# A change to a kernel

A Trainium2 kernel in Tile for eight cores. Each change is traced through the code before it is run; then its result is given, and at the end why.

## The inputs

From the reference program:

~~~python
kernel_name = 'mk_seq_preln_d1_jaxref_r4_5f5f25'
~~~

The reference program's inputs, by name, type and shape, before any split over the cores:

~~~text
L0_attn_x: bfloat16 [4, 512, 512]
L0_attn_W_in: bfloat16 [2048, 512]
L0_attn_conv_w: bfloat16 [1024, 1, 4]
L0_attn_conv_b: bfloat16 [1024]
L0_attn_W_out: bfloat16 [512, 1024]
L0_attn_W_mlp1: bfloat16 [2048, 512]
L0_attn_W_mlp2: bfloat16 [512, 2048]
L0_ffn_gate_w: bfloat16 [16, 512]
L0_ffn_gate_b: bfloat16 [16]
L0_ffn_w1: bfloat16 [16, 352, 512]
L0_ffn_b1: bfloat16 [16, 352]
L0_ffn_w2: bfloat16 [16, 512, 352]
L0_ffn_b2: bfloat16 [16, 512]
L0_ffn_w3: bfloat16 [16, 352, 512]
L0_ffn_b3: bfloat16 [16, 352]
L0_ffn_ws1: bfloat16 [704, 512]
L0_ffn_bs1: bfloat16 [704]
L0_ffn_ws2: bfloat16 [512, 704]
L0_ffn_bs2: bfloat16 [512]
L0_ffn_ws3: bfloat16 [704, 512]
L0_ffn_bs3: bfloat16 [704]
~~~

## The kernel

This version passes the check below.

~~~python
from contextlib import ExitStack
import ml_dtypes
import numpy as np
import concourse.bass as bass
from concourse import mybir
from concourse.kernels.custom_comms.operand import DstId, remote_transfer
from concourse.libnrt import PhysicalAddress, get_dma_mask_from_physical, logical_to_physical_core_id
BF = mybir.dt.bfloat16
F32 = mybir.dt.float32
I32 = mybir.dt.int32
AF = mybir.ActivationFunctionType
ALU = mybir.AluOpType
ACT = mybir.EngineType.Activation
DVE = mybir.EngineType.DVE
PE = mybir.EngineType.PE
POOL = mybir.EngineType.Pool
SP = mybir.EngineType.SP
P = 128
D = 512
T = 256
E = 16
H = 352
HS = 704
EPS = 1e-5
SLOTS = 6 * T
TABW = P + T + 2 * E + 4 + P + 1
PAD = 32
FIX = 8
def input_shard_spec():
    return {}
def kernel(tc, ins, outs):
    nc = tc.nc
    x_in = ins["L0_attn_x"][:].rearrange("b t d -> (b t) d")
    w_in = ins["L0_attn_W_in"]
    conv_w = ins["L0_attn_conv_w"]
    conv_b = ins["L0_attn_conv_b"]
    w_out = ins["L0_attn_W_out"]
    w_m1 = ins["L0_attn_W_mlp1"]
    w_m2 = ins["L0_attn_W_mlp2"]
    w1f = ins["L0_ffn_w1"][:].rearrange("e h d -> (e h) d")
    w3f = ins["L0_ffn_w3"][:].rearrange("e h d -> (e h) d")
    w2f = ins["L0_ffn_w2"][:].rearrange("e d h -> (e d) h")
    out = outs[0]
    ident_d = nc.inline_tensor(np.eye(P).astype(ml_dtypes.bfloat16), name="ident_tab")
    tab = np.zeros((P, TABW), np.float32)
    tab[:, 0:P] = np.triu(np.ones((P, P)))
    tab[:, P : P + T] = np.arange(1, T + 1)[None, :]
    tab[0:E, P + T : P + T + E] = np.triu(np.ones((E, E)), 1)
    tab[0:E, P + T + E : P + T + 2 * E] = np.eye(E)
    c0 = P + T + 2 * E
    for e in range(FIX, E):
        tab[e, c0 + (e - FIX) // 2] = 1.0
        tab[e, c0 + 4 + P] = (e - FIX) // 2
        for p in range(96):
            if p % E >= FIX and (p % E) // 2 == e // 2:
                tab[e, c0 + 4 + p] = 1.0
    place = np.zeros((P, 6), np.float32)
    place[:, 1] = np.arange(P) + 1
    for p in range(96):
        if p % E >= FIX:
            place[p, 0:2] = 2, p - p % E + FIX + p % 2 + 1
            place[p, 2:] = (np.arange(4) - (p % E - FIX) // 2) / 8
    place_d = nc.inline_tensor(place, name="place_tab")
    tab_d = nc.inline_tensor(tab.astype(ml_dtypes.bfloat16), name="route_tab")
    mask_d = nc.inline_tensor(
        np.repeat((np.arange(8) % 2).astype(np.float32)[:, None], 4, axis=1), name="halo_tab"
    )
    pid = nc.scalar.partition_id()
    with ExitStack() as st:
        const = st.enter_context(tc.sbuf_pool(name="const", bufs=1))
        wa = st.enter_context(tc.sbuf_pool(name="wa", bufs=1))
        we = st.enter_context(tc.sbuf_pool(name="we", bufs=2))
        act = st.enter_context(tc.sbuf_pool(name="act", bufs=1))
        work = st.enter_context(tc.sbuf_pool(name="work", bufs=3))
        ps_acc = st.enter_context(tc.psum_pool(name="ps_acc", bufs=2))
        ps_mm = st.enter_context(tc.psum_pool(name="ps_mm", bufs=1))
        xt = act.tile([P, 2, D], BF, name="xt", tag="xt")
        xv = x_in[bass.ds(pid * T, T), :].rearrange("(n p) d -> p n d", p=P)
        nc.scalar.dma_start(out=xt[:, 0, :], in_=xv[:, 0, :])
        xh = act.tile([4, D], BF, name="xh", tag="xh")
        nc.scalar.dma_start(out=xh[:], in_=x_in[bass.ds((pid // 2) * 512 + 252, 4), :])
        nc.scalar.dma_start(out=xt[:, 1, :], in_=xv[:, 1, :])
        hm = const.tile([4, 1], F32, name="hm")
        nc.scalar.dma_start(out=hm[:], in_=mask_d[bass.ds(pid, 1), :].rearrange("o p -> p o"))
        ident = const.tile([P, P], BF, name="ident")
        nc.gpsimd.dma_start(out=ident[:], in_=ident_d[:, :])
        banks = [ps_mm.tile([P, 512], F32, name=f"bank{i}") for i in range(6)]
        eps = const.tile([P, 1], F32, name="eps")
        nc.vector.memset(eps[:], EPS)
        warm = const.tile([P, 1], F32, name="warm")
        nc.scalar.activation(warm[:], eps[:], AF.Sqrt)
        idle = act.tile([P, 512], BF, name="idle", tag="sq")
        nc.vector.memset(idle[:], 0.0)
        for b in banks:
            nc.vector.memset(b[:], 0.0)
        for _ in range(18):
            nc.tensor.matmul(banks[0][:], idle[:, 0:P], idle[:], start=True, stop=True)
        silu = [act.tile([P, T], BF, name=f"silu{i}") for i in range(3)]
        for b in silu:
            nc.gpsimd.memset(b[:], 0.0)
        turn = [0]
        def bank():
            turn[0] += 1
            return banks[turn[0] % 6]
        def wtile(name, cols, rows):
            return wa.tile([P, cols, rows], BF, name=name, tag=name)
        wi = wtile("wi", 16, 512)
        for hf in range(2):
            for z in range(2):
                r0 = z * 1024 + hf * 512
                b0 = hf * 8 + z * 4
                nc.sync.dma_start_transpose(out=wi[:, b0 : b0 + 4, :], in_=w_in[r0 : r0 + 512, :])
        woT = wtile("woT", 8, 512)
        nc.sync.dma_start_transpose(out=woT[:], in_=w_out[:, :])
        m1T = wtile("m1T", 4, 2048)
        nc.sync.dma_start_transpose(out=m1T[:], in_=w_m1[:, :])
        m2T = wtile("m2T", 16, 512)
        nc.sync.dma_start_transpose(out=m2T[:], in_=w_m2[:, :])
        s1T = wtile("s1T", 4, HS)
        nc.sync.dma_start_transpose(out=s1T[:], in_=ins["L0_ffn_ws1"][:, :])
        s3T = wtile("s3T", 4, HS)
        nc.sync.dma_start_transpose(out=s3T[:], in_=ins["L0_ffn_ws3"][:, :])
        s2T = wtile("s2T", 6, 512)
        nc.sync.dma_start_transpose(out=s2T[:, 0:5, :], in_=ins["L0_ffn_ws2"][:, 0:640])
        nc.sync.dma_start_transpose(out=s2T[:, 5:6, :], in_=ins["L0_ffn_ws2"][:, 576:704])
        w1h, w3h, w2h = (ins[f"L0_ffn_w{i}"][:].tensor for i in (1, 3, 2))
        def buffers(e0):
            pool, tags = (wa, ("wi", "m1T", "woT")) if e0 == 8 else (we, ("w1T", "w3T", "w2T"))
            w1t = pool.tile([P, 4, 4 * H + PAD], BF, name=f"w1T{e0}", tag=tags[0])
            w3t = pool.tile([P, 4, 4 * H + PAD], BF, name=f"w3T{e0}", tag=tags[1])
            w2t = pool.tile([P, 3, 4 * D], BF, name=f"w2T{e0}", tag=tags[2])
            return w1t, w3t, w2t
        def load_four(e0):
            w1t, w3t, w2t = buffers(e0)
            for t, wf in ((w1t, w1f), (w3t, w3f)):
                nc.sync.dma_start_transpose(out=t[:, :, 0 : 4 * H], in_=wf[e0 * H : (e0 + 4) * H, :])
                nc.gpsimd.memset(t[:, :, 4 * H :], 0.0)
            nc.sync.dma_start_transpose(
                out=w2t[:], in_=bass.AP(w2h, e0 * D * H, [[H, 4 * D], [1, 3 * P]])
            )
            return [(w1t, w3t, w2t, j) for j in range(4)]
        def load_pairs(e0, pairs):
            w1t, w3t, w2t = buffers(e0)
            for j, g in zip((0, 2), pairs):
                lead = PAD if j == 0 else 0
                c0 = PAD + j * H
                for t, wh in ((w1t, w1h), (w3t, w3h)):
                    rows = bass.AP(wh, (FIX * H - lead) * D, [[2 * H * D, 4], [D, 2 * H + lead], [1, D]])
                    nc.sync.dma_start_transpose(
                        out=t[:, :, c0 - lead : c0 + 2 * H],
                        in_=rows[bass.ds(g, 1)].rearrange("o r d -> (o r) d"),
                    )
                rows = bass.AP(w2h, FIX * D * H - PAD, [[2 * D * H, 4], [H, 2 * D], [1, 3 * P]])
                nc.sync.dma_start_transpose(
                    out=w2t[:, :, j * D : (j + 2) * D],
                    in_=rows[bass.ds(g, 1)].rearrange("o r h -> (o r) h"),
                )
            return [(w1t, w3t, w2t, j) for j in range(4)]
        mv = act.tile([P, 3, 2], F32, name="mv")
        st6 = act.tile([P, 3, 6], F32, name="st6")
        nc.vector.memset(mv[:], 1.0)
        rows = const.tile([P, P], BF, name="rows")
        nc.vector.memset(rows[:], 0.0)
        minus_half = const.tile([P, 1], F32, name="minus_half")
        nc.vector.memset(minus_half[:], -0.5)
        sa = act.tile([P, 3], F32, name="sa")
        sb = act.tile([P, 3], F32, name="sb")
        sc = act.tile([P, 3], F32, name="sc")
        r1 = act.tile([P, 3], F32, name="r1")
        def stats(c, src, parts):
            nc.vector.bn_stats(out=st6[0:parts, c, :], in_=src)
            nc.vector.bn_aggr(out=mv[0:parts, c, :], in_=st6[0:parts, c, :])
        def roots(cs):
            nc.scalar.activation(sb[:, cs], mv[:, cs, 1], AF.Sqrt)
            nc.scalar.activation(sa[:, cs], mv[:, cs, 1], AF.Sqrt, bias=eps[:])
        def scales(cs):
            nc.vector.scalar_tensor_tensor(
                out=sc[:, cs], in0=sa[:, cs], scalar=float(1e-12 / np.sqrt(D)), in1=sb[:, cs],
                op0=ALU.mult, op1=ALU.max,
            )
            nc.vector.reciprocal(sc[:, cs], sc[:, cs])
        def flip(dst, src, kparts=P):
            bv = bank()[:].bitcast(BF)
            tp = bv[:, 0:512].rearrange("p (k t) -> p k t", k=4)
            for k in range(4):
                nc.tensor.transpose(
                    tp[:, k, 0:kparts], src[0:kparts, k * P : (k + 1) * P], ident[0:kparts, 0:kparts]
                )
            nc.vector.tensor_copy(dst, tp[:, :, 0:kparts])
        hT = act.tile([P, 4, T + 4], BF, name="hT", tag="hT")
        def first_h(n):
            h = work.tile([P, D], BF, name="h", tag="a1")
            nc.vector.tensor_scalar(
                out=h[:], in0=xt[:, n, :], scalar1=mv[:, 2 * n, 0:1], scalar2=sc[:, 2 * n : 2 * n + 1],
                op0=ALU.subtract, op1=ALU.mult,
            )
            return h
        rows_c = const.tile([8, P], BF, name="rows_c")
        nc.scalar.dma_start(out=rows_c[:], in_=conv_b[:].rearrange("(i p) -> i p", p=P))
        cwb = const.tile([P, 8, 4], BF, name="cwb")
        nc.scalar.dma_start(out=cwb[:], in_=conv_w[:].rearrange("(i p) o k -> p i (o k)", p=P))
        cw = const.tile([P, 8, 4], F32, name="cw")
        biasC = const.tile([P, 8], F32, name="biasC")
        hh = act.tile([4, D], BF, name="hh", tag="hh")
        with tc.manual_schedule(engines={DVE, ACT, PE}):
            stats(0, xt[:, 0, :], P)
            stats(1, xh[:], 4)
            roots(slice(0, 2))
            stats(2, xt[:, 1, :], P)
            scales(slice(0, 2))
            nc.vector.tensor_tensor(out=sc[0:4, 1:2], in0=sc[0:4, 1:2], in1=hm[:], op=ALU.mult)
            h0 = first_h(0)
            nc.vector.tensor_scalar(
                out=hh[:], in0=xh[:], scalar1=mv[0:4, 1, 0:1], scalar2=sc[0:4, 1:2],
                op0=ALU.subtract, op1=ALU.mult,
            )
            flip(hT[:, :, 4 : 4 + P], h0)
            flip(hT[:, :, 0:4], hh, 4)
            roots(slice(2, 3))
            nc.scalar.activation(warm[:], sa[:, 2:3], AF.Silu)
            nc.vector.tensor_copy(cw[:], cwb[:])
            bv = bank()[:].bitcast(BF)
            nc.tensor.transpose(bv[:, 0:8], rows_c[:], ident[0:8, 0:8])
            nc.vector.tensor_copy(biasC[:], bv[:, 0:8])
        scales(slice(2, 3))
        flip(hT[:, :, 4 + P : 4 + T], first_h(1))
        for bi, b in enumerate((ins["L0_ffn_b1"], ins["L0_ffn_b3"])):
            for i in range(3):
                r0 = bi * 48 + i * E
                hi, lo = min((i + 1) * P, H), max(i * P - PAD, 0)
                nc.gpsimd.dma_start(out=rows[r0 : r0 + FIX, 0 : hi - i * P], in_=b[0:FIX, i * P : hi])
                nc.gpsimd.dma_start(
                    out=rows[r0 + FIX : r0 + E, lo - i * P + PAD :], in_=b[FIX:E, lo : (i + 1) * P - PAD]
                )
        for bi, b in enumerate((ins["L0_ffn_bs1"], ins["L0_ffn_bs3"])):
            r0 = 96 + bi * 6
            nc.gpsimd.dma_start(
                out=rows[r0 : r0 + 5, :], in_=b[0:640].rearrange("(i p) -> i p", p=P)
            )
            nc.gpsimd.dma_start(
                out=rows[r0 + 5 : r0 + 6, :], in_=b[576:704].rearrange("(i p) -> i p", p=P)
            )
        gw = const.tile([E, D], BF, name="gw")
        nc.gpsimd.dma_start(out=gw[:], in_=ins["L0_ffn_gate_w"][:, :])
        gbb = const.tile([P, E], BF, name="gbb")
        nc.gpsimd.dma_start(
            out=gbb[:], in_=ins["L0_ffn_gate_b"][:].rearrange("(o e) -> o e", o=1).broadcast_to([P, E])
        )
        b2e = const.tile([E + 1, D], BF, name="b2e")
        nc.gpsimd.dma_start(out=b2e[0:E, :], in_=ins["L0_ffn_b2"][:, :])
        nc.gpsimd.dma_start(
            out=b2e[E : E + 1, :], in_=ins["L0_ffn_bs2"][:].rearrange("(o d) -> o d", o=1)
        )
        rt = const.tile([P, TABW], BF, name="rt")
        nc.gpsimd.dma_start(out=rt[:], in_=tab_d[:, :])
        tri, iota1, tab16 = rt[:, 0:P], rt[:, P : P + T], rt[0:E, P + T : P + T + 2 * E]
        c0 = P + T + 2 * E
        in_pair, same_pair, pair_no = rt[0:E, c0 : c0 + 4], rt[0:E, c0 + 4 : c0 + 4 + P], rt[0:E, c0 + 4 + P :]
        place_t = const.tile([P, 6], F32, name="place_t")
        nc.gpsimd.dma_start(out=place_t[:], in_=place_d[:, :])
        keep = const.tile([P, 2], F32, name="keep")
        nc.vector.memset(keep[:], 1.0)
        nc.vector.memset(keep[96:P, 0:1], 0.0)
        nc.vector.memset(keep[0:32, 1:2], 0.0)
        ones = const.tile([P, P], BF, name="ones")
        nc.vector.memset(ones[:], 1.0)
        biasT = const.tile([P, P], F32, name="biasT")
        y0 = act.tile([P, 2, D], F32, name="y0", tag="ya")
        sx = act.tile([P, 8, T], BF, name="sx", tag="sxg")
        g = act.tile([P, 8, T], BF, name="g")
        diag = act.tile([P, 32, P], BF, name="diag", tag="diag")
        def taps(i):
            for j in range(4):
                nc.vector.tensor_scalar(
                    out=diag[:, i * 4 + j, :], in0=ident[:], scalar1=cw[:, i, j : j + 1], scalar2=None,
                    op0=ALU.mult,
                )
        def xpart(i, n):
            pm = bank()
            for ii in range(2):
                c0 = ((i + ii) % 4) * P
                b0 = (i // 4) * 8
                for k in range(4):
                    nc.tensor.matmul(
                        pm[:, ii * 256 : ii * 256 + P + 4], wi[:, b0 + k, c0 : c0 + P],
                        hT[:, k, n * P : n * P + P + 4], start=(k == 0), stop=(k == 3),
                    )
            xs = work.tile([P, 2, P + 4], BF, name="xs", tag="xs")
            src = pm[:].rearrange("p (a t) -> p a t", a=2)[:, :, 0 : P + 4]
            if n == 0:
                nc.scalar.activation(xs[:], src, AF.Copy)
            else:
                nc.vector.tensor_copy(xs[:], src)
            return xs
        def conv(hf, n, xss):
            pc = bank()
            for ii in range(4):
                i = hf * 4 + ii
                for j in range(4):
                    nc.tensor.matmul(
                        pc[:, ii * P : (ii + 1) * P], diag[:, i * 4 + j, :],
                        xss[ii // 2][:, ii % 2, 1 + j : 1 + j + P], start=(j == 0), stop=(j == 3),
                    )
                nc.scalar.activation(
                    sx[:, i, n * P : (n + 1) * P], pc[:, ii * P : (ii + 1) * P], AF.Silu,
                    bias=biasC[:, i : i + 1],
                )
        def zpart(hf, n):
            pm = bank()
            for ii in range(4):
                for k in range(4):
                    nc.tensor.matmul(
                        pm[:, ii * P : (ii + 1) * P], wi[:, hf * 8 + 4 + k, ii * P : (ii + 1) * P],
                        hT[:, k, 4 + n * P : 4 + (n + 1) * P], start=(k == 0), stop=(k == 3),
                    )
            sz = work.tile([P, 4, P], BF, name="sz", tag="a1")
            nc.scalar.activation(sz[:].rearrange("p a t -> p (a t)"), pm[:], AF.Silu)
            return sz
        def gate(hf, n, sz):
            tok = slice(n * P, (n + 1) * P)
            nc.vector.tensor_tensor(
                out=g[:, hf * 4 : hf * 4 + 4, tok], in0=sx[:, hf * 4 : hf * 4 + 4, tok], in1=sz[:], op=ALU.mult
            )
        def win(n):
            for hf in range(2):
                xss = []
                for i in range(0, 4, 2):
                    if n == 0:
                        taps(4 * hf + i)
                        taps(4 * hf + i + 1)
                    xss.append(xpart(4 * hf + i, n))
                sz = zpart(hf, n)
                conv(hf, n, xss)
                gate(hf, n, sz)
        nb = act.tile([P, 2], F32, name="nb")
        x2 = act.tile([P, 2, D], F32, name="x2")
        ss2 = act.tile([P, 2], F32, name="ss2")
        h2T = act.tile([P, 4, T], BF, name="h2T", tag="h2T")
        def wout(n):
            pa = ps_acc.tile([P, 512], F32, name="pa", tag="acc")
            for k in range(8):
                nc.tensor.matmul(
                    pa[:], g[:, k, n * P : (n + 1) * P], woT[:, k, :], start=(k == 0), stop=(k == 7)
                )
            nc.vector.tensor_tensor(out=x2[:, n, :], in0=pa[:], in1=y0[:, n, :], op=ALU.add)
            sq = act.tile([P, D], BF, name="sq", tag="sq")
            nc.scalar.activation(sq[:], x2[:, n, :], AF.Square, accum_out=ss2[:, n : n + 1])
            s1 = ss2[:, n : n + 1]
            nc.vector.tensor_scalar_max(s1, s1, 1e-24)
            nc.gpsimd.tensor_tensor(out=s1, in0=s1, in1=minus_half[:], op=ALU.pow)
            h = work.tile([P, D], BF, name="h", tag="a1")
            nc.vector.tensor_scalar(
                out=h[:], in0=x2[:, n, :], scalar1=s1, scalar2=float(np.sqrt(D)),
                op0=ALU.mult, op1=ALU.mult,
            )
            nc.vector.tensor_tensor(out=x2[:, n, :], in0=x2[:, n, :], in1=xt[:, n, :], op=ALU.add)
            return h
        r = act.tile([P, 16, T], BF, name="r", tag="diag")
        def mlp1(n):
            for i in range(0, 16, 4):
                pm = bank()
                for ii in range(4):
                    c0 = (i + ii) * P
                    for k in range(4):
                        nc.tensor.matmul(
                            pm[:, ii * P : (ii + 1) * P], m1T[:, k, c0 : c0 + P],
                            h2T[:, k, n * P : (n + 1) * P], start=(k == 0), stop=(k == 3),
                        )
                rv = r[:, i : i + 4, n * P : (n + 1) * P]
                pv = pm[:].rearrange("p (a t) -> p a t", a=4)
                if (i // 4) % 2 == 0 or n == 0:
                    nc.scalar.activation(rv, pv, AF.Relu)
                else:
                    nc.vector.tensor_scalar_max(rv, pv, 0.0)
        xo = act.tile([P, 2, D], F32, name="xo", tag="ya")
        xn = act.tile([P, 2, D], BF, name="xn", tag="hT")
        st2 = act.tile([P, 2, 6], F32, name="st2")
        mv2 = act.tile([P, 2, 2], F32, name="mv2")
        r2 = act.tile([P, 2], F32, name="r2")
        def mlp2(n, mid=None):
            pa = ps_acc.tile([P, 512], F32, name="pa", tag="acc")
            for k in range(16):
                if k == 13 and mid:
                    mid()
                nc.tensor.matmul(
                    pa[:], r[:, k, n * P : (n + 1) * P], m2T[:, k, :],
                    start=(k == 0), stop=(k == 15),
                )
            nc.vector.tensor_tensor(out=xo[:, n, :], in0=pa[:], in1=x2[:, n, :], op=ALU.add)
            nc.vector.bn_stats(out=st2[:, n, :], in_=xo[:, n, :])
            nc.vector.bn_aggr(out=mv2[:, n, :], in_=st2[:, n, :])
            s1 = r2[:, n : n + 1]
            nc.vector.tensor_scalar_add(s1, mv2[:, n, 1:2], EPS)
            nc.gpsimd.tensor_tensor(out=s1, in0=s1, in1=minus_half[:], op=ALU.pow)
            nc.vector.tensor_scalar(
                out=xn[:, n, :], in0=xo[:, n, :], scalar1=mv2[:, n, 0:1], scalar2=s1,
                op0=ALU.subtract, op1=ALU.mult,
            )
        win(0)
        nc.vector.reciprocal(r1[:], sa[:])
        nc.vector.scalar_tensor_tensor(
            out=nb[:], in0=mv[:, 0:3:2, 0], scalar=-1.0, in1=r1[:, 0:3:2], op0=ALU.mult, op1=ALU.mult
        )
        for n in range(2):
            nc.scalar.activation(
                y0[:, n, :], xt[:, n, :], AF.Identity, bias=nb[:, n : n + 1], scale=r1[:, 2 * n : 2 * n + 1]
            )
        h0 = wout(0)
        win(1)
        flip(h2T[:, :, 0:P], h0)
        mlp1(0)
        h1 = wout(1)
        mlp2(0, lambda: flip(h2T[:, :, P:T], h1))
        gwT = const.tile([P, 4, E], BF, name="gwT")
        flip(gwT[:], gw, E)
        bv = bank()[:].bitcast(BF)
        nc.tensor.transpose(bv[:, 0:P], rows[:], ident[:])
        nc.vector.tensor_copy(biasT[:], bv[:, 0:P])
        gb = const.tile([P, E], F32, name="gb")
        nc.vector.tensor_copy(gb[:], gbb[:])
        mlp1(1)
        xnT = act.tile([P, 4, T], BF, name="xnT", tag="h2T")
        flip(xnT[:, :, 0:P], xn[:, 0, :])
        mlp2(1)
        cext = act.tile([P, 2, E + 1], F32, name="cext")
        nc.vector.memset(cext[:], 1.0)
        cbf = act.tile([P, 2, E + 1], BF, name="cbf")
        cT = act.tile([E + 1, T], BF, name="cT", tag="sq")
        msk = act.tile([P, 2, E], BF, name="msk")
        q = act.tile([P, 2, E], F32, name="q")
        cnt = act.tile([E, 1], BF, name="cnt")
        cntp = act.tile([E, 4], BF, name="cntp")
        ni = act.tile([1, 2 * E], I32, name="ni")
        ex = act.tile([P, 2, E], F32, name="ex")
        bi = act.tile([P, 2, E], F32, name="bi")
        m8 = act.tile([P, 2, 8], F32, name="m8")
        nm = act.tile([P, 2], F32, name="nm")
        sm = act.tile([P, 2], F32, name="sm")
        pg = bank()
        def logits(n):
            for k in range(4):
                nc.tensor.matmul(
                    pg[:, n * E : (n + 1) * E], xnT[:, k, n * P : (n + 1) * P], gwT[:, k, :],
                    start=(k == 0), stop=(k == 3),
                )
        def router():
            pv = pg[:, 0 : 2 * E].rearrange("p (n e) -> p n e", n=2)
            nc.vector.reduce_max(nm[:], pv, axis=mybir.AxisListType.X)
            nc.vector.tensor_scalar_mul(nm[:], nm[:], -1.0)
            yield
            for n in range(2):
                nc.scalar.activation(
                    ex[:, n, :], pv[:, n, :], AF.Exp, bias=nm[:, n : n + 1], accum_out=sm[:, n : n + 1]
                )
            yield
            nc.vector.reciprocal(sm[:], sm[:])
            for n in range(2):
                nc.vector.scalar_tensor_tensor(
                    out=bi[:, n, :], in0=ex[:, n, :], scalar=sm[:, n : n + 1], in1=gb[:],
                    op0=ALU.mult, op1=ALU.add,
                )
            for n in range(2):
                nc.vector.max(m8[:, n, :], bi[:, n, :])
            for n in range(2):
                nc.vector.tensor_scalar(
                    out=msk[:, n, :], in0=bi[:, n, :], scalar1=m8[:, n, 5:6], scalar2=None, op0=ALU.is_ge
                )
        def weights():
            for n in range(2):
                nc.vector.scalar_tensor_tensor(
                    out=cext[:, n, 0:E], in0=ex[:, n, :], scalar=sm[:, n : n + 1], in1=msk[:, n, :],
                    op0=ALU.mult, op1=ALU.mult,
                )
            nc.vector.tensor_copy(cbf[:], cext[:])
        def positions(mid):
            pq = bank()
            nc.tensor.matmul(pq[0:E, 64:65], msk[:, 0, :], ones[:, 0:1], start=True, stop=False)
            nc.tensor.matmul(pq[0:E, 64:65], msk[:, 1, :], ones[:, 0:1], start=False, stop=True)
            nc.vector.tensor_copy(cnt[:], pq[0:E, 64:65])
            mid()
            nc.vector.tensor_scalar(
                out=cntp[:], in0=in_pair, scalar1=pq[0:E, 64:65], scalar2=None, op0=ALU.mult
            )
            nc.tensor.matmul(pq[:, 0:E], tri, msk[:, 0, :], start=True, stop=True)
            nc.tensor.matmul(pq[:, E : 2 * E], tri, msk[:, 1, :], start=True, stop=False)
            nc.tensor.matmul(pq[:, E : 2 * E], ones[:], msk[:, 0, :], start=False, stop=True)
            nc.tensor.matmul(pq[0:1, 128 : 128 + 2 * E], cnt[:], tab16, start=True, stop=True)
            nc.tensor.matmul(pq[:, 192:196], ones[0:E, :], cntp[:], start=True, stop=True)
            nc.tensor.matmul(pq[:, 196:197], same_pair, cnt[:], start=True, stop=True)
            nc.vector.tensor_tensor(
                out=q[:], in0=pq[:, 0 : 2 * E].rearrange("p (n e) -> p n e", n=2), in1=msk[:], op=ALU.mult
            )
            nc.vector.tensor_scalar_max(ni[0:1, E : 2 * E], pq[0:1, 128 + E : 128 + 2 * E], 1.0)
            nc.vector.tensor_scalar_min(ni[0:1, 0:E], pq[0:1, 128 : 128 + E], float(SLOTS))
            return pq
        gs = act.tile([P, 6, T], BF, name="gs", tag="sxg")
        SOFF = (0, 128, 256, 384, 512, 576)
        def shared1_mm(i, n, pm, wj):
            wt = (s1T, s3T)[wj]
            for ii in range(2):
                o = SOFF[i + ii]
                c0 = wj * 256 + ii * P
                for k in range(4):
                    nc.tensor.matmul(
                        pm[:, c0 : c0 + P], wt[:, k, o : o + P],
                        xnT[:, k, n * P : (n + 1) * P], start=(k == 0), stop=(k == 3),
                    )
        def shared1_silu(i, n, pm, ii):
            nc.scalar.activation(
                gs[:, i + ii, n * P : (n + 1) * P], pm[:, ii * P : (ii + 1) * P], AF.Silu,
                bias=biasT[:, 96 + i + ii : 97 + i + ii],
            )
        def shared1_mul(i, n, pm, ii):
            gv = gs[:, i + ii, n * P : (n + 1) * P]
            nc.vector.scalar_tensor_tensor(
                out=gv, in0=pm[:, 256 + ii * P : 384 + ii * P],
                scalar=biasT[:, 102 + i + ii : 103 + i + ii], in1=gv, op0=ALU.add, op1=ALU.mult,
            )
        def shared1(i, n, dve=True):
            pm = bank()
            for wj in range(2):
                shared1_mm(i, n, pm, wj)
            for ii in range(2):
                shared1_silu(i, n, pm, ii)
            if dve:
                for ii in range(2):
                    shared1_mul(i, n, pm, ii)
            return pm
        acc = []
        def shared2(n, ks):
            if ks[0] == 0:
                acc.append(ps_acc.tile([P, 512], F32, name="pa", tag="acc"))
            for k in ks:
                r0 = 64 if k == 5 else 0
                nc.tensor.matmul(
                    acc[n][:], gs[r0:, k, n * P : (n + 1) * P], s2T[r0:, k, :], start=(k == 0), stop=False
                )
        def bias2(n):
            nc.tensor.matmul(acc[n][:], cT[:, n * P : (n + 1) * P], b2e[:], start=False, stop=False)
        experts = load_four(0) + load_four(4)
        yo = act.tile([P, 2, D], BF, name="yo", tag="xt")
        ypk_t = wa.tile([P, 4, SLOTS + T], BF, name="ypk", tag="m2T")
        ypk = [ypk_t[:, 2 * i : 2 * i + 2] for i in range(2)]
        pcw = act.tile([P, 2, SLOTS + T], BF, name="pcw", tag="diag")
        def widths(eng, e0, two):
            regs = [eng.alloc_register(f"cnt_{eng.engine.name}_{e0 + j}") for j in range(4)]
            eng.load(regs, (ni if e0 < FIX else ns)[0:1, E + e0 : E + e0 + 4])
            eng.move_shape([eng.shape_register(e0 + j) for j in range(4)], [[(1, rg)] for rg in regs])
            if two:
                eng.move_shape(
                    [eng.shape_register(E + e0 + j) for j in range(4)], [[(1, rg), (T, 2)] for rg in regs]
                )
        def dy(eng, ap, e):
            return ap.shape_from_register(eng.shape_register(e))
        def onehot(e):
            pe = work.tile([P, 2, T], BF, name="pe", tag="a1")
            for n in range(2):
                qe = (q[:, n] if e < FIX else qcs[:, n])[:, e : e + 1]
                nc.vector.tensor_scalar(
                    out=pe[:, n, :], in0=iota1, scalar1=qe, scalar2=None, op0=ALU.is_equal
                )
            return pe
        off = []
        load4 = act.tile([P, 5], F32, name="load4")
        ahead = act.tile([P, 4], F32, name="ahead")
        pos = act.tile([P, 1], F32, name="pos")
        perm = act.tile([P, P], BF, name="perm")
        later = act.tile([E, E], BF, name="later")
        ns = act.tile([1, 3 * E], I32, name="ns")
        qbf = act.tile([P, 2, E], BF, name="qbf")
        qT = act.tile([E, T], BF, name="qT", tag="xh")
        qcs = act.tile([P, 4, E], F32, name="qcs")
        biasS = act.tile([P, P], F32, name="biasS", tag="hh")
        def ranks():
            nc.vector.tensor_copy(load4[:], pq[:, 192:197])
            nc.vector.scalar_tensor_tensor(
                out=ahead[:], in0=load4[:, 0:4], scalar=load4[:, 4:5], in1=place_t[:, 2:6],
                op0=ALU.subtract, op1=ALU.is_gt, accum_out=pos[:],
            )
            nc.vector.tensor_scalar(
                out=pos[:], in0=pos[:], scalar1=place_t[:, 0:1], scalar2=place_t[:, 1:2],
                op0=ALU.mult, op1=ALU.add,
            )
            nc.vector.tensor_scalar(
                out=perm[:], in0=iota1[:, 0:P], scalar1=pos[:], scalar2=None, op0=ALU.is_equal
            )
            nc.vector.tensor_scalar(
                out=later[:], in0=iota1[0:E, 0:E], scalar1=pos[0:E, :], scalar2=None, op0=ALU.is_gt
            )
        def sorted_row():
            b = bank()
            nc.tensor.matmul(b[0:1, 0:E], cnt[:], later[:], start=True, stop=True)
            nc.tensor.matmul(b[0:1, E : 2 * E], cnt[:], perm[0:E, 0:E], start=True, stop=True)
            nc.tensor.matmul(b[0:1, 2 * E : 3 * E], pair_no, perm[0:E, 0:E], start=True, stop=True)
            nc.vector.tensor_scalar_min(ns[0:1, 2 * E :], b[0:1, 2 * E : 3 * E], 3.0)
            nc.vector.tensor_scalar_min(ns[0:1, 0:E], b[0:1, 0:E], float(SLOTS))
            nc.vector.tensor_scalar_max(ns[0:1, E : 2 * E], b[0:1, E : 2 * E], 1.0)
        def sorted_flip():
            bv = bank()[:].bitcast(BF)
            for n in range(2):
                nc.tensor.transpose(bv[0 : E + 1, n * P : (n + 1) * P], cbf[:, n, :], ident[:])
                nc.tensor.transpose(bv[0:E, T + n * P : T + (n + 1) * P], qbf[:, n, :], ident[:])
            nc.vector.tensor_copy(cT[:], bv[0 : E + 1, 0:T])
            nc.vector.tensor_copy(qT[:], bv[0:E, T : 2 * T])
        def sorted_columns():
            b = bank()
            for m, t in enumerate((qT, cT)):
                for n in range(2):
                    c0 = (2 * m + n) * E
                    nc.tensor.matmul(
                        b[:, c0 : c0 + E], t[0:E, n * P : (n + 1) * P], perm[0:E, 0:E], start=True, stop=True
                    )
            nc.tensor.matmul(b[:, P : 2 * P], rows[:], perm[:], start=True, stop=True)
            nc.vector.tensor_copy(qcs[:].rearrange("p a e -> p (a e)"), b[:, 0 : 4 * E])
            nc.vector.tensor_copy(biasS[:], b[:, P : 2 * P])
        def pack_weights(e, at):
            for n in range(2):
                qe = (q[:, n] if e < FIX else qcs[:, n])[:, e : e + 1]
                ce = (cext[:, n] if e < FIX else qcs[:, 2 + n])[:, e : e + 1]
                nc.gpsimd.tensor_scalar(
                    out=pcw[:, n, bass.ds(at, T)], in0=iota1, scalar1=qe, scalar2=ce,
                    op0=ALU.is_equal, op1=ALU.mult,
                )
        def gather(e, pe):
            xg = work.tile([P, 4, T], BF, name="xg", tag="xg")
            for kk in range(2):
                pm = bank()
                for k2 in range(2):
                    k = kk * 2 + k2
                    for n in range(2):
                        nc.tensor.matmul(
                            dy(nc.tensor, pm[:, k2 * T : (k2 + 1) * T], e), xn[:, n, k * P : (k + 1) * P],
                            dy(nc.tensor, pe[:, n, :], e), start=(n == 0), stop=(n == 1),
                        )
                nc.scalar.activation(
                    dy(nc.scalar, xg[:, kk * 2 : kk * 2 + 2, :].rearrange("p a t -> p (a t)"), E + e),
                    dy(nc.scalar, pm[:], E + e), AF.Copy,
                )
            return xg
        def hidden(e, xg):
            w1T, w3T, _, j = experts[e]
            ge = work.tile([P, 3, T], BF, name="ge", tag="ge")
            bias = biasT if e < FIX else biasS
            for i in range(3):
                o = i * P
                c1, c3 = i * 16 + e, 48 + i * 16 + e
                pm = bank()
                for wj, wt in enumerate((w1T, w3T)):
                    for k in range(4):
                        nc.tensor.matmul(
                            dy(nc.tensor, pm[:, wj * T : (wj + 1) * T], e),
                            wt[:, k, j * H + o : j * H + o + P],
                            dy(nc.tensor, xg[:, k, :], e), start=(k == 0), stop=(k == 3),
                        )
                s = silu[i]
                nc.scalar.activation(
                    dy(nc.scalar, s[:], e), dy(nc.scalar, pm[:, 0:T], e), AF.Silu,
                    bias=bias[:, c1 : c1 + 1],
                    scale=keep[:, 0:1] if i == 2 and e < FIX else keep[:, 1:2] if i == 0 and e >= FIX else 1.0,
                )
                nc.vector.scalar_tensor_tensor(
                    out=ge[:, i, :], in0=pm[:, T : 2 * T], scalar=bias[:, c3 : c3 + 1],
                    in1=s[:], op0=ALU.add, op1=ALU.mult,
                )
            return ge
        def second(e, ge):
            _, _, w2T, j = experts[e]
            for kk in range(2):
                pm = bank()
                for k2 in range(2):
                    c0 = j * D + (kk * 2 + k2) * P
                    for i in range(3):
                        nc.tensor.matmul(
                            dy(nc.tensor, pm[:, k2 * T : (k2 + 1) * T], e), w2T[:, i, c0 : c0 + P],
                            dy(nc.tensor, ge[:, i, :], e), start=(i == 0), stop=(i == 2),
                        )
                dst = ypk[kk][:, :, bass.ds(off[e], T)]
                src = pm[:].rearrange("p (a t) -> p a t", a=2)
                if kk == 0 and e >= E - 4:
                    nc.vector.tensor_copy(dst, src)
                else:
                    nc.scalar.activation(dst, src, AF.Copy)
        def lift_weights(j, bv, c0):
            for n in range(2):
                nc.tensor.transpose(
                    bv[:, c0 + n * P : c0 + (n + 1) * P], pcw[:, n, j * P : (j + 1) * P], ident[:]
                )
        def lift_rows(j, bv, c0):
            for k in range(4):
                nc.tensor.transpose(
                    bv[:, c0 + k * P : c0 + (k + 1) * P], ypk[k // 2][:, k % 2, j * P : (j + 1) * P], ident[:]
                )
        def lift(j, on_act):
            bv = bank()[:].bitcast(BF)
            so = work.tile([P, 6 * P], BF, name="so", tag="so")
            lift_weights(j, bv, 512)
            lift_rows(j, bv, 0)
            if on_act:
                nc.scalar.activation(so[:], bv[:, 0 : 6 * P], AF.Copy)
            else:
                nc.vector.tensor_copy(so[:], bv[:, 0 : 6 * P])
            return so[:, 512:768], so[:, 0:512]
        def scatter(so, n, final):
            wts, rows_ = so
            nc.tensor.matmul(acc[n][:], wts[:, n * P : (n + 1) * P], rows_, start=False, stop=final)
        def regs(e0):
            widths(nc.tensor, e0, False)
            widths(nc.scalar, e0, True)
            off.extend(
                nc.values_load_multi_w_load_instructions(
                    (ni if e0 < FIX else ns)[0:1, e0 : e0 + 4], engines=(DVE, ACT), min_val=0, max_val=SLOTS,
                    skip_runtime_bounds_check_because="offsets are clamped to [0, SLOTS] where they are computed",
                )[1]
            )
        pes, xgs, ges = [], [], []
        lifted = 0
        waiting = []
        lw = None
        def last_weights(j0):
            bv = bank()[:].bitcast(BF)
            m = SLOTS // P - j0
            lw = work.tile([P, 3 * T], BF, name="lw", tag="xg")
            for i in range(m):
                lift_weights(j0 + i, bv, i * T)
            nc.vector.tensor_copy(lw[:, 0 : m * T], bv[:, 0 : m * T])
            return lw
        def step(e, mid=None):
            nonlocal lifted, lw
            spread = SLOTS // 4 * max(0, (e - 1 - FIX) // 2)
            upto = max(0, SLOTS - T * (E + 1 - e), spread) // P
            if e < E - 1:
                upto = min(upto, lifted + 2)
            if e % 4 == 2 and e + 2 < E:
                regs(e + 2)
            if e + 1 < E:
                xgs.append(gather(e + 1, pes[e + 1]))
            for so in waiting:
                for n in range(2):
                    scatter(so, n, False)
            if e < E - 1:
                ges.append(hidden(e, xgs[e]))
            if mid:
                mid()
            sos = [lift(j, e + 3 >= E and (j - lifted) % 2 == 0) for j in range(lifted, upto)]
            lifted = upto
            if e >= 1:
                second(e - 1, ges[e - 1])
            if e == E - 2:
                ges.append(hidden(e + 1, xgs[e + 1]))
            if e == E - 3:
                lw = last_weights(9)
            if e == E - 1:
                second(e, ges[e])
            waiting[:] = sos
            if e + 3 < E:
                pes.append(onehot(e + 3))
        order = ExitStack()
        order.enter_context(tc.manual_schedule(engines={PE, ACT, DVE, POOL}))
        logits(0)
        pa0 = shared1(0, 0, dve=False)
        pb0 = shared1(2, 0, dve=False)
        for ii in range(2):
            shared1_mul(0, 0, pa0, ii)
        pc0 = bank()
        shared1_mm(4, 0, pc0, 0)
        flip(xnT[:, :, P:T], xn[:, 1, :])
        shared1_mm(4, 0, pc0, 1)
        logits(1)
        shared1_mul(2, 0, pb0, 0)
        parts = router()
        next(parts)
        shared1_mul(2, 0, pb0, 1)
        next(parts)
        next(parts, None)
        pa1 = bank()
        for wj in range(2):
            shared1_mm(0, 1, pa1, wj)
        pb1 = bank()
        for wj in range(2):
            shared1_mm(2, 1, pb1, wj)
        for ii in range(2):
            shared1_silu(4, 0, pc0, ii)
        for ii in range(2):
            shared1_silu(0, 1, pa1, ii)
        pq = positions(lambda: shared2(0, range(0, 2)))
        for ii in range(2):
            shared1_silu(2, 1, pb1, ii)
        pes.append(onehot(0))
        for ii in range(2):
            shared1_mul(4, 0, pc0, ii)
        pes.append(onehot(1))
        weights()
        nc.vector.tensor_copy(qbf[:], q[:])
        shared2(0, range(2, 4))
        regs(0)
        xgs.append(gather(0, pes[0]))
        for ii in range(2):
            shared1_mul(0, 1, pa1, ii)
        for ii in range(2):
            shared1_mul(2, 1, pb1, ii)
        ranks()
        pes.append(onehot(2))
        step(0)
        sorted_row()
        sorted_flip()
        pairs = nc.values_load_multi_w_load_instructions(
            ns[0:1, 2 * E + FIX : 3 * E : 2], engines=(SP,), min_val=0, max_val=3,
            skip_runtime_bounds_check_because="pair numbers are below 4 where they are computed",
        )[1]
        experts += load_pairs(8, pairs[0:2]) + load_pairs(12, pairs[2:4])
        every_t = wa.tile([P, 2, 8, D], BF, name="every", tag="wi")
        every = [every_t[:, n] for n in range(2)]
        def pack_four(e0):
            poff = nc.values_load_multi_w_load_instructions(
                (ni if e0 < FIX else ns)[0:1, e0 : e0 + 4], engines=(POOL,), min_val=0, max_val=SLOTS,
                skip_runtime_bounds_check_because="offsets are clamped to [0, SLOTS] where they are computed",
            )[1]
            for j in range(4):
                pack_weights(e0 + j, poff[j])
        pack_four(0)
        pack_four(4)
        step(1)
        sorted_columns()
        pack_four(8)
        pack_four(12)
        shared2(0, range(4, 6))
        step(2)
        step(3, lambda: shared1(4, 1))
        shared2(1, range(0, 3))
        step(4)
        shared2(1, range(3, 6))
        step(5)
        bias2(0)
        bias2(1)
        for e in range(6, E - 1):
            step(e)
        of = out[:].rearrange("b t d -> (b t) d").rearrange("(r n p) d -> p r n d", r=8, p=P)
        nc.gpsimd.memset(every_t[:].rearrange("p n r d -> p (n r d)").bitcast(F32), 0.0)
        with tc.collective(
            replica_groups=[list(range(8))], shared_outs=[every_t[:]], sems=2
        ) as cc:
            step(E - 1)
            for so in waiting:
                for n in range(2):
                    scatter(so, n, False)
            sos = []
            for i, j in enumerate(range(lifted, SLOTS // P)):
                bv = bank()[:].bitcast(BF)
                lift_rows(j, bv, 0)
                so = work.tile([P, 512], BF, name="so", tag="so")
                if i == 1:
                    nc.scalar.activation(so[:], bv[:, 0:512], AF.Copy)
                else:
                    nc.vector.tensor_copy(so[:], bv[:, 0:512])
                sos.append((lw[:, i * T : (i + 1) * T], so[:]))
            for n in range(2):
                for i, so in enumerate(sos):
                    scatter(so, n, i == len(sos) - 1)
                nc.vector.tensor_tensor(out=yo[:, n, :], in0=acc[n][:], in1=xo[:, n, :], op=ALU.add)
            order.close()
            for arm in tc.SwitchCoreId([POOL], n=256):
                rank, src = arm.logical % 8, arm.pa.phys
                dst = logical_to_physical_core_id(arm.logical - rank, arm.node_id_4, trn_type="TRN2")
                to = PhysicalAddress.from_phys(dst)
                if not rank:
                    cc.wait_entry_barrier(synchronizes=[every_t[:]])
                for n in range(2):
                    if rank:
                        cc.remote_dma_fused([
                            remote_transfer(
                                dst_ids=[DstId(rid=to.rid, pnc=to.pnc)],
                                dma_engine_mask=get_dma_mask_from_physical(src, dst),
                                remote_sem=cc.sems[n].sem, src=yo[:, n, :], dst=every[n][:, rank, :],
                            )
                        ])
                    else:
                        chip = [
                            logical_to_physical_core_id(arm.logical + k, arm.node_id_4, trn_type="TRN2")
                            for k in range(1, 8)
                        ]
                        total = sum(bin(get_dma_mask_from_physical(c, src)).count("1") for c in chip)
                        cc.wait_inc(cc.sems[n], total, acquire=[every[n]])
        nc.scalar.dma_start(out=of[:, 0], in_=yo[:])
        for n in range(2):
            nc.sync.dma_start(out=of[:, 1:8, n, :], in_=every[n][:, 1:8])
~~~

## The check

Each version is built for the chip and then run in the instruction-level simulator with its race detector on. The run must end, and the outputs must be finite and agree with the reference within bounds. A version can fail by a data race, a semaphore race, a deadlock, NaN or inf, wrong values, a read of memory that it has not written, or a refusal by the build. The simulator fills memory that was never written with NaN and refuses most reads of bytes that still belong to an earlier tile. Tile gives a tile its slot at its first write; tiles of one tag take their slots in the order in which the code first writes them, while other ready work may be reordered; a deadlock over slots is found when the kernel is built. The race detector takes semaphore waits and drains, with what follows from them, as order. Queue order serves between TensorE's matmuls and transposes, except in the row-tile case below; on another engine it does not order a compute instruction's write after an earlier compute instruction's read, whatever the distance. It also counts as data races, when nothing orders them, two engines on one PSUM bank and 32-partition quadrant, reads included; two matmuls from different row tiles of one tiling mode into one bank and quadrant; and two Pool instructions in which different Q7 cores both read or both write the same 16 partitions, the cores being counted from each operand's start partition. A wait on an engine's compute instruction covers its earlier compute instructions. Most reads of SBUF or PSUM bytes last written under another tensor's name are refused, padding included.

## Change 1, to the kernel above

~~~diff
--- before.py
+++ after.py
@@ -692,6 +692,14 @@
                 )
         def lift(j, on_act):
             bv = bank()[:].bitcast(BF)
+            if j in lw:
+                so = work.tile([P, 4 * P], BF, name="so", tag="so")
+                lift_rows(j, bv, 0)
+                if on_act:
+                    nc.scalar.activation(so[:], bv[:, 0 : 4 * P], AF.Copy)
+                else:
+                    nc.vector.tensor_copy(so[:], bv[:, 0 : 4 * P])
+                return lw[j], so[:]
             so = work.tile([P, 6 * P], BF, name="so", tag="so")
             lift_weights(j, bv, 512)
             lift_rows(j, bv, 0)
@@ -715,17 +723,16 @@
         pes, xgs, ges = [], [], []
         lifted = 0
         waiting = []
-        lw = None
+        lw = {}
         def last_weights(j0):
             bv = bank()[:].bitcast(BF)
-            m = SLOTS // P - j0
-            lw = work.tile([P, 3 * T], BF, name="lw", tag="xg")
-            for i in range(m):
+            t = act.tile([P, 3 * T], BF, name=f"lw{j0}")
+            for i in range(3):
                 lift_weights(j0 + i, bv, i * T)
-            nc.vector.tensor_copy(lw[:, 0 : m * T], bv[:, 0 : m * T])
-            return lw
+                lw[j0 + i] = t[:, i * T : (i + 1) * T]
+            nc.vector.tensor_copy(t[:], bv[:, 0 : 3 * T])
         def step(e, mid=None):
-            nonlocal lifted, lw
+            nonlocal lifted
             spread = SLOTS // 4 * max(0, (e - 1 - FIX) // 2)
             upto = max(0, SLOTS - T * (E + 1 - e), spread) // P
             if e < E - 1:
@@ -748,7 +755,8 @@
             if e == E - 2:
                 ges.append(hidden(e + 1, xgs[e + 1]))
             if e == E - 3:
-                lw = last_weights(9)
+                last_weights(6)
+                last_weights(9)
             if e == E - 1:
                 second(e, ges[e])
             waiting[:] = sos
@@ -830,6 +838,11 @@
         step(4)
         shared2(1, range(3, 6))
         step(5)
+        xo_parts = act.tile([P, 2, D], BF, name="xo_parts")
+        nc.vector.tensor_copy(xo_parts[:, 0, :], xo[:, 1, :])
+        nc.vector.tensor_tensor(out=xo_parts[:, 1, :], in0=xo[:, 1, :], in1=xo_parts[:, 0, :], op=ALU.subtract)
+        for i in range(2):
+            nc.tensor.matmul(acc[1][:], ident[:], xo_parts[:, i, :], start=False, stop=False)
         bias2(0)
         bias2(1)
         for e in range(6, E - 1):
@@ -843,20 +856,13 @@
             for so in waiting:
                 for n in range(2):
                     scatter(so, n, False)
-            sos = []
-            for i, j in enumerate(range(lifted, SLOTS // P)):
-                bv = bank()[:].bitcast(BF)
-                lift_rows(j, bv, 0)
-                so = work.tile([P, 512], BF, name="so", tag="so")
-                if i == 1:
-                    nc.scalar.activation(so[:], bv[:, 0:512], AF.Copy)
-                else:
-                    nc.vector.tensor_copy(so[:], bv[:, 0:512])
-                sos.append((lw[:, i * T : (i + 1) * T], so[:]))
+            sos = [lift(j, (j - lifted) % 2 == 1) for j in range(lifted, SLOTS // P)]
             for n in range(2):
                 for i, so in enumerate(sos):
                     scatter(so, n, i == len(sos) - 1)
-                nc.vector.tensor_tensor(out=yo[:, n, :], in0=acc[n][:], in1=xo[:, n, :], op=ALU.add)
+            nc.vector.tensor_tensor(out=yo[:, 0, :], in0=acc[0][:], in1=xo[:, 0, :], op=ALU.add)
+            nc.scalar.activation(yo[:, 1, 0:T], acc[1][:, 0:T], AF.Copy)
+            nc.vector.tensor_copy(yo[:, 1, T:], acc[1][:, T:])
             order.close()
             for arm in tc.SwitchCoreId([POOL], n=256):
                 rank, src = arm.logical % 8, arm.pa.phys
~~~

### Trace

1. The hunks, in order:
- `lift`: a branch on `j in lw`. It uses a `so` of [P, 512] in tag "so", one PSUM bank from `bank()`, and returns `lw[j]`.
- `lw = {}` replaces `lw = None`. `last_weights` now writes an `act` tile named `lw{j0}`, [P, 768] BF, in place of a `work` tile in tag "xg".
- `step`: `nonlocal` drops `lw`, and step 13 calls `last_weights(6)` and `last_weights(9)`.
- After `step(5)`: `xo_parts`, an `act` tile [P, 2, 512] BF, two DVE writes, and two identity matmuls into `acc[1]`.
- Tail: lifts go through `lift`. `yo[:, 0]` still adds `xo`, while `yo[:, 1]` is copied half by ACT and half by DVE.

2. Lift indices. After step 13, `spread = 384 * ((13-1-8)//2) = 768` and `SLOTS - 256*4 = 512`, so `upto` is at most 6. Step 14 has `spread` = 384*2 = 768 and 1536-768 = 768, so 6 again. Step 15 has `spread` = 384*3 = 1152 and 1536-512 = 1024, giving 9, with no cap. It lifts 6, 7, 8 and the tail lifts 9, 10, 11. Does `lw` hold any key too early? It is filled in step 13 after that step's `hidden` and `sos`, so keys 6 to 11 exist from step 14 on. Every lifted j from 6 up finds its weights. Were a lift of 6 to come earlier, the old branch would still do it.

3. Contents of `lw`. `last_weights(6)` transposes `pcw` columns 768 to 1535 in blocks of 128, two n each, into 3*256 = 768 BF columns. That is 1536 B of one 2 KiB bank. `lw[6+i]` is `t[:, i*256:(i+1)*256]`, and `scatter` takes `wts[:, n*P:(n+1)*P]`, which is the same layout as `so[:, 512:768]`. The dictionary slices are taken before the copy in Python, but they are only views. The copy to `t[:]` is traced before any scatter reads them.
 Is `pcw` final by then? `pack_four(12)` is traced before `step(2)`, so all Pool writes precede the transposes in the code and are tracked as dependencies. This closes.

4. Rows. `lift_rows(j, bv, 0)` fills BF columns 0 to 511, and the copies read exactly `0 : 4 * P`. Slots 6 to 8 are lifted in step 15 before `second(15)`, which is the old order. The tail gives ACT to (j-9)%2 == 1, i.e. j = 10, the same as the old `i == 1`. Tag "so" has 3 buffers. In step 15, three tiles are written and read in the `waiting` scatters traced before the tail lifts. Then three more take the slots, released by those scatters. No cycle arises.

5. The `xo` fold. Is `acc[1]` open? `shared2(1, range(0, 3))` began the group with `start=(k == 0)`, and `shared2(1, range(3, 6))` continued it. The identity matmuls use `start=False`, so the bits are set and they add. They carry `stop=False`, and the closing matmul remains the last scatter. `xo[:, 1]` was written in `mlp2(1)`. The bf16 rounding plus the bf16 remainder leaves about 2^-17 relative error, small beside the bf16 output `yo`. Operands are BF in SBUF with K = 128 and N = 512, one bank, which is legal. DVE reads F32 and BF inputs from SBUF, also legal. `acc[0]` keeps the explicit add, so neither half is counted twice.

6. The split evacuation of `acc[1]`. Could ACT and DVE collide in that bank? The Trainium skill's PSUM page names ACT and DVE reads of one bank and quadrant as a collision. Both instructions read the same named tile. Tile's bank tracking serializes a same-bank pair on two engines within a tensor, and the manual schedule fixes order rather than removing dependencies. The halves of `yo[:, 1]` are disjoint, and both precede the DMA that reads the tile.

7. Space: is there room for the new tiles? The old `lw` sat inside tag "xg", which stays at 2048 B because of `xg`, so nothing is returned. New: 1536 + 1536 + 2048 = 5120 B per partition. The rest needs adding in bytes, padded to 32 B.
- const: hm, eps, warm, minus_half, biasC, gbb, place_t, keep at 32 each = 256; ident, rows, rows_c, ones 1024; cwb 64; cw 128; gw 1024; b2e 1024; rt 1098 padded to 1120; biasT 512; gwT 128; gb 64. Sum 5344.
- wa: wi 16384; m1T 16384; woT max(8192, 12288) = 12288; m2T 16384; s1T 5632; s3T 5632; s2T 6144. Sum 78848.
- we: 2 * (11520 + 11520 + 12288) = 70656.
- work: 3 * (a1 1024 + xs 544 + xg 2048 + ge 1536 + so 1536) = 20064.

8. The `act` pool. Large tags: xt 2048, xh 1024, sq 1024, silu 1536, hT 2080, hh 1024, ya 4096, sxg 4096, g 4096, diag 8192, x2 4096, h2T 2048. Sum 35360. Small ones:
- mv 32, st6 96, sa/sb/sc/r1 128, nb 32, ss2 32, st2 64, mv2 32, r2 32: 448.
- cext 160, cbf 96, msk 64, q 128, cnt 32, cntp 32, ni 128, ex 128, bi 128, m8 64, nm 32, sm 32: 1024.
- load4, ahead, pos 96, perm 256, later 32, ns 192, qbf 64, qcs 256: 896.
 Sum 2368, so `act` is 37728.

9. Total before the change: 5344 + 78848 + 70656 + 20064 + 37728 = 212640 B. The Trainium skill's SBUF page gives 224 KiB active less 16 KiB of DMA-descriptor scratch, i.e. 212992 B. The passing kernel fits with 352 B left. After the change the sum is 217760 B, which is 4768 B over.

10. Can any new tile share? `lw6`, `lw9` and `xo_parts` carry no `tag`, and their names match no earlier tile. If the default tag for `t` were the variable name, both `lw` tiles would share one slot of 1536 B. The growth would then be 3584 B, still 3232 B over. In that case the second write would also wait on scatters traced later. Even `xo_parts` alone, 2048 B, exceeds 352 B. All five SBUF pools are entered in the same `ExitStack` and stay open together, so no pool's room is given back.

11. PSUM is unchanged: six banks and two accumulators, eight in all.

12. Weighing: indices, accumulation flags and order all close. The space does not, on either reading of the tags, and that is met at build time before anything runs. The remaining doubt is the exact usable size, which the skill marks as approximate. The forecast is a refusal by the build for lack of SBUF.

Verdict before the run: the build refuses it (chance of passing: 9 in 100).

### Result

The version was refused by the build.

~~~text
ValueError: Not enough space for pool "work" with 19.59375 kb per partition, max_allocated=0 in MemoryType.SB. There was 14.78125 kb per partition left
Pool allocated at kernel.py:85
~~~

## Trying a fix

Steps 7, 9 and 10 found it: `lw6`, `lw9` and `xo_parts` add 5120 B. Pool "work" wants 19.59375 kb, the 20064 B of step 7, with 14.78125 kb left: short by 4928 B, against the 4768 B of step 9. The repair places all three tiles in slots already dead.

~~~diff
--- before.py
+++ after.py
@@ -727,5 +727,5 @@
         def last_weights(j0):
             bv = bank()[:].bitcast(BF)
-            t = act.tile([P, 3 * T], BF, name=f"lw{j0}")
+            t = wa.tile([P, 3 * T], BF, name=f"lw{j0}", tag="s1T" if j0 == 6 else "s3T")
             for i in range(3):
                 lift_weights(j0 + i, bv, i * T)
@@ -839,5 +839,5 @@
         shared2(1, range(3, 6))
         step(5)
-        xo_parts = act.tile([P, 2, D], BF, name="xo_parts")
+        xo_parts = act.tile([P, 2, D], BF, name="xo_parts", tag="h2T")
         nc.vector.tensor_copy(xo_parts[:, 0, :], xo[:, 1, :])
         nc.vector.tensor_tensor(out=xo_parts[:, 1, :], in0=xo[:, 1, :], in1=xo_parts[:, 0, :], op=ALU.subtract)
~~~

`s1T`, `s3T` and `xnT` are last read by `shared1(4, 1)` in step 3, before any new tile is written. The slots of 5632, 5632 and 2048 B hold 1536, 1536 and 2048 B, and every byte read is written first. Returning 5120 B leaves "work" 19.78125 kb, 192 B spare. New waits look only to earlier work, so no slot cycle is expected. A fault in the fold or the split copy, never yet run, remains the main risk. Chance of passing: 88 in 100.

The patched version passed the check.

The run confirms that the three tiles fit in the slots of `s1T`, `s3T` and `xnT`, and that the fold and the split copy pass the check; the patched version was not run on a chip. The patch cures the fault and gives up no part of the change. For their slots, the new tiles wait only for accesses traced before them. `xo_parts` would also fit tag "sxg", whose `gs` is last read before `step(5)`.

## Why change 1 failed

Each tag or name keeps its own slots while its pool is open, at the size of its largest tile, and all open SBUF pools share one partition budget. The rule comes from the code and the message; the Trainium skill's SBUF page gives the roughly 208 KiB usable. Before the change, `lw` lay in tag "xg" of `work`, whose slots `xg` sized anyway, and the fold's tile did not exist.

On a chip. The build refuses this version, so no program exists and nothing reaches a chip.

The trace in hindsight. The forecast was right, and for the right cause. Steps 7 to 10 decided it.

Step 9, "fits with 352 B left" and "4768 B over": with 4928 B missing and 5120 B added, the passing kernel had 192 B left. The trace's total is 160 B short against a 212992 B limit. Its tile sums recount correctly, so those bytes are not in any printed tile or the limit is lower. Step 10 repeats the error in "3232 B over" and "exceeds 352 B": on its reading the overrun would be 3392 B, and the margin is 192 B.

The message does not name the slots of `lw6` and `lw9`. One shared slot would make the growth 3584 B and leave 18720 B before the change, too little for the `work` pool of the kernel that passed, so the two had separate slots.

Step 3, "columns 768 to 1535", is wrong for one call: `last_weights(6)` transposes `pcw` columns 768 to 1151, three blocks of 128 for each n, and `last_weights(9)` takes 1152 to 1535. The 768 output columns and the conclusion stand. The indices, accumulation and ordering of steps 2 to 6 were not run in the failing version; the patched version keeps them and passed.

To carry over. When a change moves a tile out of a shared tag or adds an untagged one in a kernel whose SBUF is nearly full, add up all open SBUF pools in bytes. Check whether the old tag shrinks at all, and whether a tile whose last read is past could lend its slot.
